# A change to a kernel

A Trainium2 kernel in raw Bass. Each change is traced through the code before it is run; then its result is given, and at the end why.

## The inputs

The reference program's inputs, by name, type and shape:

~~~text
L0_attn_a_x: float32 [4, 2048, 256]
L0_attn_a_W: float32 [256, 256]
L0_attn_a_b: float32 [256]
L0_attn_b_Wq: float32 [1024, 256]
L0_attn_b_bq: float32 [1024]
L0_attn_b_Wk: float32 [1024, 256]
L0_attn_b_bk: float32 [1024]
L0_attn_b_Wv: float32 [1024, 256]
L0_attn_b_bv: float32 [1024]
L0_attn_b_Wo: float32 [256, 1024]
L0_attn_b_bo: float32 [256]
L0_ffn_W_r: float32 [256, 256]
L0_ffn_W_k: float32 [256, 256]
L0_ffn_W_v: float32 [256, 256]
L0_ffn_mu_r: float32 [256]
L0_ffn_mu_k: float32 [256]
~~~

## The kernel

This version passes the check below. Parts that the changes do not touch are left out, as marked.

~~~python
from contextlib import ExitStack
import concourse.bass as bass
import numpy as np
from concourse import mybir
F32 = mybir.dt.float32
F32R = mybir.dt.float32r
F16 = mybir.dt.float16
BF16 = mybir.dt.bfloat16
U32 = mybir.dt.uint32
ALU = mybir.AluOpType
ACT = mybir.ActivationFunctionType
AX = mybir.AxisListType
P = 128
BATCH, SEQ, C = 4, 2048, 256
NBLK = BATCH * SEQ // P
BPB = SEQ // P
CK = C // P
EPS = 1e-5
HEADS, HD = 16, 64
QKV = HEADS * HD
GROUP = 4
NG = HEADS // GROUP
SCALE = 1.0 / float(np.sqrt(HD))
MASKED = -1e30
W_TOP = 2.0**4
O_TOP = 2.0**10
S_LEAST = 2.0**-16
O_LEAST = 2.0**-40
BIAS_SHARE = 2.0**-8
EXPONENT = 0x7F800000
class Need:
    def __init__(self, eng):
        self.eng = eng
    def __call__(self, sem, count):
        if not isinstance(count, int) or count > 0:
            self.eng.wait_ge(sem, count)
def identity(nc, pool, tile, made, n=1):
    nc.gpsimd.memset(tile[:, :], 0.0).then_inc(made, 1)
    pool.wait_ge(made, n)
    nc.gpsimd.affine_select(out=tile[:, :], in_=tile[:, :], compare_op=ALU.not_equal, fill=1.0,
                            base=0, pattern=[[-1, P]], channel_multiplier=1).then_inc(made, 1)
def ffn_constants(nc, stack):
    def sb(what, shape, dt=F32):
        return stack.enter_context(nc.sbuf_tensor(f"ffn_{what}", shape, dt))
    return (sb("w_h", [P, 2, CK, C], F32R), sb("w_l", [P, 2, CK, C], F32R), sb("w_v", [P, CK, C]),
            sb("mu", [P, 2, CK]), sb("mu_rest", [P, 2, CK]), sb("ident", [P, P]))
def ffn_phase(nc, sems, name, x_in, x_out, tiles, weights=None, value=None, side=None):
    CB = 4
    N = CB * P
    CHUNKS = NBLK // CB
    CPB = CHUNKS // BATCH
    SLOTS = 6
    AHEAD = 4
    R, K = 0, 1
    HIGH, LOW = 0, 1
    TERMS = ((HIGH, HIGH), (LOW, HIGH), (HIGH, LOW))
    RUN = range(-AHEAD, CHUNKS + 3)
    BEHIND_NTH = {(R, 1): 0, (K, 1): 1, (R, 0): 2, (K, 0): 3}
    BEHIND_LAST = (3, 1)
    MIX_NTH = {(K, 1): 0, (K, 0): 1, (R, 0): 2, (R, 1): 3}
    MIX_LAST = {K: 1, R: 3}
    MIXED_LAST = (2, 3)
    MATRIX_NTH = {K: 0, R: 1}
    def sem(what):
        return sems.enter_context(nc.semaphore(f"{name}_{what}"))
    def done(c, nth=0, of=1):
        return of * c + nth + 1
    def last_first(c, h):
        return done(c, 1 - h, 2)
    def in_turn(c, h):
        return done(c, h, 2)
    def real(c):
        return 0 <= c < CHUNKS
    with ExitStack() as mem:
        def sb(what, shape, dt=F32):
            return mem.enter_context(nc.sbuf_tensor(f"{name}_{what}", shape, dt))
        def bank(what):
            return mem.enter_context(nc.psum_tensor(f"{name}_{what}", [P, 2, 512], F32))
        x = sb("x", [P, SLOTS, CB, C])
        xn = sb("xn", [P, 2, CB, C])
        stats = sb("stats", [P, 2, CB, 6])
        mv = sb("mv", [P, 2, CB, 2])
        veps = sb("veps", [P, 2, CB])
        rstd = sb("rstd", [P, 2, CB])
        shift = sb("shift", [P, 2, CB])
        power = sb("power", [P, CB])
        eps = sb("eps", [P, CB])
        zero = sb("zero", [P, 2, CK, 1])
        behind = sb("behind", [P, 2, CK, 2 * N + 1])
        mix = sb("mix", [P, 2, CK, N])
# ... lines 91 to 96 left out
        w_h, w_l, w_v, mu, mu_rest, ident = tiles
        WR, WK = range(2)
        t_ps = bank("t_ps")
        k_ps = bank("k_ps")
        r_ps = bank("r_ps")
        v_ps = bank("v_ps")
# ... lines 103 to 119 left out
        low_made = sem("low_made")
        k_done = sem("k_done")
        relu_made = sem("relu_made")
        act_made = sem("act_made")
        r_done = sem("r_done")
        gate_made = sem("gate_made")
        v_done = sem("v_done")
        gated_made = sem("gated_made")
        x_made = sem("x_made")
        READY = 3 if weights is None else 5
        if weights is not None:
            w_raw = sb("w_raw", [P, 2, CK, C])
            consts = sem("consts")
            rest_made = sem("rest_made")
        if value is not None:
            value_wt, value_b = value
            wa = sb("wa", [P, CK, C])
            ba = sb("ba", [P, C])
            vb = sb("vb", [P, BATCH, C])
            value_in = sem("value_in")
            wa_in = sem("wa_in")
            va_stats = sem("va_stats")
            va_mv = sem("va_mv")
            va_veps = sem("va_veps")
            va_rstd = sem("va_rstd")
            va_xn = sem("va_xn")
            va_t = sem("va_t")
            va_xt = sem("va_xt")
            va_done = sem("va_done")
            vb_made = sem("vb_made")
        def loads(c):
            return 32 * (c // SLOTS) + 16
        def stores(c):
            return 32 * (c // SLOTS) + 32
        def chunk(ap, c):
            return ap[:, c * CB:(c + 1) * CB, :]
        def halved(tile, c, h):
            return tile[:, c % SLOTS, 2 * h:2 * h + 2, :].rearrange("p a c -> p (a c)")
        block = mem.enter_context(nc.Block())
        @block.sync
        def _(sp):
            need = Need(sp)
            if value is not None:
                sp.dma_start(xn[:, 0, :, :], x_in[1, 0:NBLK:BPB, :].partition_broadcast(P)).then_inc(value_in, 16)
            def fetch(c):
                if real(c):
                    need(moved[c % SLOTS], stores(c - SLOTS))
                    sp.dma_start(x[:, c % SLOTS, :, :], chunk(x_in, c)).then_inc(moved[c % SLOTS], 16)
            def store(c):
                if real(c):
                    sp.wait_ge(x_made, in_turn(c, 1))
                    sp.dma_start(chunk(x_out, c), x[:, c % SLOTS, :, :]).then_inc(moved[c % SLOTS], 16)
            for c in RUN:
                store(c - 1)
                fetch(c + AHEAD)
                if side is not None:
                    side.sync(sp, c)
            for c in range(CHUNKS - SLOTS, CHUNKS):
                sp.wait_ge(moved[c % SLOTS], stores(c))
        @block.gpsimd
        def _(pool):
            need = Need(pool)
            nc.gpsimd.memset(power[:, :], -0.5).then_inc(ready, 1)
            nc.gpsimd.memset(eps[:, :], EPS).then_inc(ready, 1)
            nc.gpsimd.memset(zero[:, :, :, :], 0.0).then_inc(ready, 1)
            if weights is not None:
                identity(nc, pool, ident, ready, 4)
            pool.wait_ge(ready, 3)
            if value is not None:
                pool.wait_ge(va_mv, 1)
                nc.gpsimd.tensor_tensor(veps[:, 1, :], mv[:, 1, :, 1], eps[:, :], ALU.add).then_inc(va_veps, 1)
                pool.wait_ge(va_veps, 1)
                nc.gpsimd.tensor_tensor(rstd[:, 1, :], veps[:, 1, :], power[:, :], ALU.pow).then_inc(va_rstd, 1)
            def std_of(c):
                if real(c):
                    pool.wait_ge(mv_made, c + 1)
                    need(xn_made, 2 * (c - 1))
                    nc.gpsimd.tensor_tensor(veps[:, c % 2, :], mv[:, c % 2, :, 1], eps[:, :],
                                            ALU.add).then_inc(veps_made, 1)
                    pool.wait_ge(veps_made, c + 1)
                    nc.gpsimd.tensor_tensor(rstd[:, c % 2, :], veps[:, c % 2, :], power[:, :],
                                            ALU.pow).then_inc(rstd_made, 1)
            def add_gated(c, h):
                if real(c):
                    pool.wait_ge(gated_made, in_turn(c, h))
                    nc.gpsimd.tensor_tensor(halved(x, c, h), halved(x, c, h), gated[:, c % 2, h, :],
                                            ALU.add).then_inc(x_made, 1)
            for c in RUN:
                add_gated(c - 2, 1)
                std_of(c + 2)
                add_gated(c - 1, 0)
        @block.vector
        def _(dve):
            need = Need(dve)
            if value is not None:
                dve.wait_ge(value_in, 16)
                for j in range(CB):
                    last = nc.vector.bn_stats(stats[:, 1, j, :], xn[:, 0, j, :])
                last.then_inc(va_stats, 1)
                dve.wait_ge(va_stats, 1)
                for j in range(CB):
                    last = nc.vector.bn_aggr(mv[:, 1, j, :], stats[:, 1, j, :])
                last.then_inc(va_mv, 1)
                dve.wait_ge(va_rstd, 1)
                for j in range(CB):
                    last = nc.vector.tensor_scalar(xn[:, 0, j, :], xn[:, 0, j, :], mv[:, 1, j, 0:1],
                                                   rstd[:, 1, j:j + 1], ALU.subtract, ALU.mult)
                last.then_inc(va_xn, 1)
            if weights is not None:
                dve.wait_ge(consts, 16 * 4)
                nc.vector.tensor_scalar(mu_rest[:, :, :], mu[:, :, :], -1.0, 1.0, ALU.mult, ALU.add).then_inc(rest_made, 1)
                dve.wait_ge(w_high, 1)
                nc.vector.tensor_tensor(w_l[:, :, :, :], w_raw[:, :, :, :], w_h[:, :, :, :].bitcast(F32),
                                        ALU.subtract).then_inc(w_low, 1)
            if value is not None:
                for b in range(BATCH):
                    dve.wait_ge(va_done, b + 1)
                    nc.vector.tensor_tensor(vb[:, b, :], (k_ps, v_ps)[b // 2][:, b % 2, 0:C],
                                            ba[:, :], ALU.add).then_inc(vb_made, 1)
            def take(c):
                if value is not None and real(c):
                    dve.wait_ge(moved[c % SLOTS], loads(c))
                    dve.wait_ge(vb_made, c // CPB + 1)
                    row = vb[:, c // CPB, :].unsqueeze(1).broadcast_to([P, CB, C])
                    nc.vector.tensor_tensor(x[:, c % SLOTS, :, :], x[:, c % SLOTS, :, :], row,
                                            ALU.add).then_inc(valued, 1)
            def moments(c):
                if real(c):
                    if value is not None:
                        dve.wait_ge(valued, c + 1)
                    else:
                        dve.wait_ge(moved[c % SLOTS], loads(c))
                    need(shift_made, c - 1)
                    for j in range(CB):
                        last = nc.vector.bn_stats(stats[:, c % 2, j, :], x[:, c % SLOTS, j, :])
                    last.then_inc(stats_made, 1)
# ... lines 256 to 260 left out
            def shift_of(c):
                if real(c):
                    dve.wait_ge(rstd_made, c + 1)
                    need(xn_made, 2 * (c - 1))
                    nc.vector.scalar_tensor_tensor(shift[:, c % 2, :], mv[:, c % 2, :, 0], -1.0, rstd[:, c % 2, :],
                                                   ALU.mult, ALU.mult).then_inc(shift_made, 1)
            def mixed(c, m, k):
                if real(c):
                    dve.wait_ge(behind_made, done(c, BEHIND_LAST[k], 4))
                    dve.wait_ge(edge_made, c // 2 + 1)
                    need(high_made, done(c - 1, MATRIX_NTH[m], 2))
                    need(low_made, done(c - 1, MATRIX_NTH[m], 2))
                    at = c % 2 * N
                    nc.vector.scalar_tensor_tensor(mix[:, m, k, :], t_ps[:, k, :], mu[:, m, k:k + 1],
                                                   behind[:, m, k, at:at + N], ALU.mult,
                                                   ALU.add).then_inc(mix_made, 1)
            def low_of(c, m):
                if real(c):
                    dve.wait_ge(high_made, done(c, MATRIX_NTH[m], 2))
                    need((r_done, k_done)[m], done(c - 2, 1, 2))
                    nc.vector.tensor_tensor(mix_l[:, c % 2, m, :, :], mix[:, m, :, :],
                                            mix_h[:, c % 2, m, :, :].bitcast(F32),
                                            ALU.subtract).then_inc(low_made, 1)
            def gate_value(c, h):
                if real(c):
                    dve.wait_ge(gate_made, last_first(c, h))
                    dve.wait_ge(v_done, in_turn(c, h))
                    need(x_made, in_turn(c - 2, h))
                    nc.vector.tensor_tensor(gated[:, c % 2, h, :], v_ps[:, h, :], gate[:, c % 2, h, :],
                                            ALU.mult).then_inc(gated_made, 1)
            for c in RUN:
                low_of(c, K)
                gate_value(c - 2, 1)
                moments(c + 2)
                low_of(c, R)
                mixed(c + 1, K, 1)
                gate_value(c - 1, 0)
                shift_of(c + 2)
                take(c + 3)
                mixed(c + 1, K, 0)
                mixed(c + 1, R, 0)
                mixed(c + 1, R, 1)
                if side is not None:
                    side.vector(dve, c)
        @block.scalar
        def _(act_e):
            need = Need(act_e)
            if value is not None:
                act_e.dma_start(wa[:, :, :], value_wt.rearrange("(k p) c -> p k c", p=P)).then_inc(wa_in, 16)
                act_e.dma_start(ba[:, :], value_b.partition_broadcast(P)).then_inc(wa_in, 16)
            if weights is not None:
                wr_t, wk_t, wv_t, mu_r, mu_k = weights
                for w, ap in ((WR, wr_t), (WK, wk_t)):
                    act_e.dma_start(w_raw[:, w, :, :], ap.rearrange("(k p) c -> p k c", p=P)).then_inc(consts, 16)
                act_e.dma_start(mu[:, R, :], mu_r).then_inc(consts, 16)
                act_e.dma_start(mu[:, K, :], mu_k).then_inc(consts, 16)
                act_e.dma_start(w_v[:, :, :], wv_t.rearrange("(k p) c -> p k c", p=P)).then_inc(wv_in, 16)
                act_e.wait_ge(consts, 16 * 4)
                nc.scalar.activation(w_h[:, :, :, :], w_raw[:, :, :, :], ACT.Copy).then_inc(w_high, 1)
            if value is not None:
                act_e.wait_ge(va_t, BATCH)
                for b in range(BATCH):
                    nc.scalar.activation(mix[:, b // 2, :, (b % 2) * P:(b % 2 + 1) * P],
                                         t_ps[:, :, b * P:(b + 1) * P], ACT.Copy).then_inc(va_xt, 1)
            if weights is not None:
                act_e.wait_ge(rest_made, 1)
            def edge(c):
                if real(c) and c % 2 == 0:
                    need(mix_made, done(c - 2, 3, 4))
                    if c % CPB == 0:
                        act_e.wait_ge(ready, 3)
                        nc.scalar.activation(behind[:, :, :, 0:1], zero[:, :, :, :], ACT.Copy).then_inc(edge_made, 1)
                    else:
                        act_e.wait_ge(behind_made, done(c - 1, 3, 4))
                        nc.scalar.activation(behind[:, :, :, 0:1], behind[:, :, :, 2 * N:2 * N + 1],
                                             ACT.Copy).then_inc(edge_made, 1)
            def behind_of(c, m, k):
                if real(c):
                    act_e.wait_ge(t_done, last_first(c, k))
                    need(mix_made, done(c - 2, MIX_NTH[m, k], 4))
                    if c % 2 == 1:
                        act_e.wait_ge(edge_made, c // 2 + 1)
                    at = c % 2 * N + 1
                    nc.scalar.activation(behind[:, m, k, at:at + N], t_ps[:, k, :], ACT.Copy,
                                         scale=mu_rest[:, m, k:k + 1]).then_inc(behind_made, 1)
            def high_of(c, m):
                if real(c):
                    act_e.wait_ge(mix_made, done(c, MIX_LAST[m], 4))
                    need((r_done, k_done)[m], done(c - 2, 1, 2))
                    nc.scalar.activation(mix_h[:, c % 2, m, :, :], mix[:, m, :, :], ACT.Copy).then_inc(high_made, 1)
            def normalize(c, part):
                if real(c):
                    act_e.wait_ge(shift_made, c + 1)
                    need(t_done, last_first(c - 2, 0))
                    if value is not None and c == 0:
                        act_e.wait_ge(va_t, BATCH)
                    for j in (2 * part, 2 * part + 1):
                        last = nc.scalar.activation(xn[:, c % 2, j, :], x[:, c % SLOTS, j, :], ACT.Identity,
                                                    bias=shift[:, c % 2, j:j + 1], scale=rstd[:, c % 2, j:j + 1])
                    last.then_inc(xn_made, 1)
            def relu_of(c, m):
                if real(c):
                    act_e.wait_ge(k_done, done(c, m, 2))
                    need(act_made, in_turn(c - 1, m))
                    nc.scalar.activation(relu[:, m, :], k_ps[:, m, :], ACT.Relu).then_inc(relu_made, 1)
            def square_of(c, m):
                if real(c):
                    act_e.wait_ge(relu_made, done(c, m, 2))
                    need(v_done, in_turn(c - 2, 1))
                    nc.scalar.activation(act[:, c % 2, m, :], relu[:, m, :], ACT.Square).then_inc(act_made, 1)
            def sigmoid_of(c, h):
                if real(c):
                    act_e.wait_ge(r_done, last_first(c, h))
                    need(gated_made, in_turn(c - 2, h))
                    nc.scalar.activation(gate[:, c % 2, h, :], r_ps[:, h, :], ACT.Sigmoid).then_inc(gate_made, 1)
            for c in RUN:
                normalize(c + 2, 0)
# ... lines 378 to 389 left out
                square_of(c + 1, 0)
                square_of(c + 1, 1)
                if side is not None:
                    side.scalar(act_e, c)
        @block.tensor
        def _(pe):
            need = Need(pe)
            w_parts = (w_h, w_l)
            if weights is not None:
                pe.wait_ge(ready, READY)
            if value is not None:
                pe.wait_ge(va_xn, 1)
                for b in range(BATCH):
                    for k in range(CK):
                        last = nc.tensor.transpose(t_ps[:, k, b * P:(b + 1) * P],
                                                   xn[:, 0, b, k * P:(k + 1) * P], ident[:, :])
                    last.then_inc(va_t, 1)
                pe.wait_ge(va_xt, BATCH)
                pe.wait_ge(wa_in, 32)
                for b in range(BATCH):
                    for k in range(CK):
                        last = nc.tensor.matmul((k_ps, v_ps)[b // 2][:, b % 2, 0:C],
                                                mix[:, b // 2, k, (b % 2) * P:(b % 2 + 1) * P], wa[:, k, :],
                                                start=k == 0, stop=k == CK - 1)
                    last.then_inc(va_done, 1)
            def transposes(c, k):
                if real(c):
                    pe.wait_ge(xn_made, 2 * (c + 1))
                    need(mix_made, done(c - 1, MIXED_LAST[k], 4))
                    for j in range(CB):
                        last = nc.tensor.transpose(t_ps[:, k, j * P:(j + 1) * P],
                                                   xn[:, c % 2, j, k * P:(k + 1) * P], ident[:, :])
                    last.then_inc(t_done, 1)
            def keys_of(c, m):
                if real(c):
                    pe.wait_ge(low_made, done(c, MATRIX_NTH[K], 2))
                    need(relu_made, done(c - 1, m, 2))
                    if weights is not None and c == 0:
                        pe.wait_ge(w_low, 1)
                        pe.wait_ge(vb_made, BATCH)
                    for n, (wp, xp) in enumerate(TERMS):
                        for k in range(CK):
# ... lines 432 to 470 left out
class Prepared:
    QN, KN, VN, ON = range(4)
    def __init__(self, nc, sems, held, wq_t, wk_t, wv_t, wo_t, bq, bk):
        def sb(what, shape, dt=F32):
            return held.enter_context(nc.sbuf_tensor(f"pre_{what}", shape, dt))
        def sem(what):
            return sems.enter_context(nc.semaphore(f"pre_{what}"))
# ... lines 478 to 491 left out
        self.w_up = sb("w_up", [P, 4])
        self.s_scale = sb("s_scale", [P, 1])
        self.o_down = sb("o_down", [P, 1])
        self.spill = nc.dram_tensor("w_max_of_partitions", (P, 4), F32, kind="Internal").ap()
        self.raw_in = sem("raw_in")
        self.w_maxed = sem("w_maxed")
        self.spilled = sem("spilled")
        self.all_in = sem("all_in")
        self.chain = sem("chain")
        self.w_upped = sem("w_upped")
        self.w_high = sem("w_high")
        self.w_low = sem("w_low")
    SPILL_AT, SCALE_AT = 3, 5
    CAST_AT = (6, 8, 10, 12)
    def sync(self, sp, c):
        if c == 0:
            for n, ap in enumerate(self.sources):
                sp.dma_start(self.raw[:, n, :].rearrange("p (k c) -> p k c", k=ap.shape[0] // P),
                             ap.rearrange("(k p) c -> p k c", p=P)).then_inc(self.raw_in, 16)
            for n, ap in enumerate(self.bias_sources):
                sp.dma_start(self.bias[:, n, :], ap).then_inc(self.raw_in, 16)
        if c == self.SPILL_AT:
            sp.wait_ge(self.w_maxed, 1)
            sp.dma_start(self.spill, self.w_max[:, :]).then_inc(self.spilled, 16)
        if c == self.SPILL_AT + 1:
            sp.wait_ge(self.spilled, 16)
            sp.dma_start(self.w_all[:, :], self.spill.rearrange("p n -> (p n)").partition_broadcast(P))\
                .then_inc(self.all_in, 16)
    def target(self, n):
        if n == self.ON:
            return (self.wo_h[:, :, :].rearrange("p a c -> p (a c)"), self.wo_l[:, :, :].rearrange("p a c -> p (a c)"),
                    self.raw[:, n, :])
        cols = slice(n * QKV, (n + 1) * QKV)
        return (self.w_h[:, :, cols], self.w_l[:, :, cols], self.raw[:, n, :].rearrange("p (k c) -> p k c", k=CK))
    def vector(self, dve, c):
        nc = self.nc
        if c in (1, 2):
            dve.wait_ge(self.raw_in, 16 * 6)
            for n in (2 * c - 2, 2 * c - 1):
                nc.vector.tensor_reduce(self.w_max[:, n:n + 1], self.raw[:, n, :], AX.X, ALU.max,
                                        apply_absolute_value=True)
        if c == 2:
            nc.vector.tensor_reduce(self.b_max[:, :], self.bias[:, :, :], AX.X, ALU.max,
                                    apply_absolute_value=True).then_inc(self.chain, 1)
            dve.wait_ge(self.chain, 1)
            nc.vector.scalar_tensor_tensor(self.w_max[:, 0:2], self.b_max[:, :], BIAS_SHARE, self.w_max[:, 0:2],
                                           ALU.mult, ALU.max).then_inc(self.w_maxed, 1)
        if c == self.SCALE_AT:
            w_pow, w_up = self.w_pow, self.w_up
            dve.wait_ge(self.all_in, 16)
            nc.vector.tensor_reduce(self.w_top[:, :], self.w_all[:, :].rearrange("p (q n) -> p n q", n=4), AX.X,
                                    ALU.max).then_inc(self.chain, 1)
            dve.wait_ge(self.chain, 2)
            nc.vector.tensor_scalar(w_pow[:, :].bitcast(U32), self.w_top[:, :].bitcast(U32), EXPONENT, None,
                                    ALU.bitwise_and).then_inc(self.chain, 1)
            dve.wait_ge(self.chain, 3)
            nc.vector.tensor_scalar(w_pow[:, 0:2], w_pow[:, 0:2], S_LEAST, 1.0 / W_TOP, ALU.max, ALU.mult)
            nc.vector.tensor_scalar(w_pow[:, 2:3], w_pow[:, 2:3], O_LEAST, 1.0 / W_TOP, ALU.max, ALU.mult)
            nc.vector.tensor_scalar(w_pow[:, 3:4], w_pow[:, 3:4], O_LEAST, 1.0 / O_TOP, ALU.max,
                                    ALU.mult).then_inc(self.chain, 1)
            dve.wait_ge(self.chain, 4)
            nc.vector.reciprocal(w_up[:, :], w_pow[:, :]).then_inc(self.w_upped, 1)
            dve.wait_ge(self.w_upped, 1)
            nc.vector.tensor_scalar(self.bias[:, 0, :], self.bias[:, 0, :], w_up[:, 0:1], None, ALU.mult)
            nc.vector.tensor_scalar(self.bias[:, 1, :], self.bias[:, 1, :], w_up[:, 1:2], None, ALU.mult)
            nc.vector.scalar_tensor_tensor(self.s_scale[:, :], w_pow[:, 0:1], -SCALE, w_pow[:, 1:2], ALU.mult, ALU.mult)
            nc.vector.tensor_tensor(self.o_down[:, :], w_pow[:, 2:3], w_pow[:, 3:4], ALU.mult)
        if c - 1 in self.CAST_AT:
            n = self.CAST_AT.index(c - 1)
            high, low, raw = self.target(n)
            dve.wait_ge(self.w_high, n + 1)
            nc.vector.scalar_tensor_tensor(low, raw, w_up_of(self, n), high, ALU.mult,
                                           ALU.subtract).then_inc(self.w_low, 1)
    def scalar(self, act, c):
        if c in self.CAST_AT:
            n = self.CAST_AT.index(c)
            high, low, raw = self.target(n)
            act.wait_ge(self.w_upped, 1)
            self.nc.scalar.activation(high, raw, ACT.Copy, scale=w_up_of(self, n)).then_inc(self.w_high, 1)
def w_up_of(prepared, n):
    return prepared.w_up[:, n:n + 1]
def attention_phase(nc, sems, x_in, x_out, pre, bv, bo, cos, sin):
    SB = 4
    NS = NBLK // SB
    SPB = SEQ // (SB * P)
    STEPS = NS * NG
    WCOLS = QKV // P
    VE = HD + 1
    HI, LO = 0, 1
    TERMS = ((HI, HI), (HI, LO), (LO, HI))
    QC, KC, VC = 0, QKV, 2 * QKV
    SLOTS = NG + 2 * SB
    HB = 4
    def sem(what):
        return sems.enter_context(nc.semaphore(f"at_{what}"))
    with ExitStack() as mem:
        def sb(what, shape, dt=F32):
            return mem.enter_context(nc.sbuf_tensor(f"at_{what}", shape, dt))
        def pb(what, shape):
            return mem.enter_context(nc.psum_tensor(f"at_{what}", shape, F32))
# ... lines 592 to 603 left out
        stats = sb("stats", [P, SB, 6])
        mv = sb("mv", [P, SB, 2])
        veps = sb("veps", [P, SB])
        rstd = sb("rstd", [P, SB])
        shift = sb("shift", [P, SB])
        power = sb("power", [P, SB])
        eps = sb("eps", [P, SB])
# ... lines 611 to 678 left out
        MADE = 10
        OUT_BIAS_MADE = 11
        block = mem.enter_context(nc.Block())
        STEPS_RUN = range(-2 * NG, STEPS + 6)
        def step(t):
            return 0 <= t < STEPS
        def big(S):
            return 0 <= S < NS
        def turned(n):
            return 16 * (n // 2 + 1)
        def xt_ready(S):
            return 16 * (S // 2 + 1)
        def tab_ready(S):
            return 32 * (S // 2 + 1)
        def own(t, b):
            return NG + SB * (t % 2) + b
        @block.sync
        def _(sp):
            need = Need(sp)
            sp.dma_start(bv_cols[:, :], bv).then_inc(const_in, 16)
            sp.dma_start(out_bias[:, :], bo.partition_broadcast(P)).then_inc(const_in, 16)
            def turn_p(t, b):
                if step(t):
                    n = 4 * t + b
                    sp.wait_ge(p_low, n + 1)
                    need(pv_done, n - 1)
                    sp.dma_start(pt[:, n % 2, :, :, :, :].rearrange("p e h s t -> p (e h s) t"),
                                 halves[:, n % HB, :, :, :].rearrange("p e h k -> p (e h k)"),
                                 transpose=True).then_inc(pt_in[n % 2], 16)
            def turn_context(t):
                if step(t):
                    sp.wait_ge(ct_low, t + 1)
                    need(o_done, SB * (t // NG - 1))
                    sp.dma_start(ct[:, t // NG % 2, t % NG, :, :, :, :].rearrange("p e b a t -> p (e b a) t"),
                                 c_halves[:, :, :, :].rearrange("p e b c -> p (e b c)"),
                                 transpose=True).then_inc(ct_in, 16)
            def turn_x(S):
                if big(S):
                    sp.wait_ge(x_low, S + 1)
                    need(v_done[1], NG * (S - 1))
                    sp.dma_start(xt[:, S % 2, :, :, :, :].rearrange("p e b k t -> p (e b k) t"),
                                 x_halves[:, :, :, :].rearrange("p e b c -> p (e b c)"),
                                 transpose=True).then_inc(xt_in[S % 2], 16)
            def load_x(S):
                if big(S):
                    need(x_low, S)
                    sp.dma_start(x_ln[:, :, :], x_in[:, SB * S:SB * (S + 1), :]).then_inc(ln_in, 16)
            def load_tables(S):
                if big(S):
                    for n in range(4):
                        need(q_made[n], NG * (S - 1))
                        need(k_made[n], NG * (S - 1))
                    at = SB * P * (S % SPB)
                    for e, table in enumerate((cos, sin)):
                        sp.dma_start(tables[:, S % 2, e, :], table[:, at:at + SB * P]).then_inc(tab_in[S % 2], 16)
            def load_residual(i):
                if step(i):
                    need(stored[i % 2], 16 * (i // 2))
                    sp.dma_start(x_res[:, i % 2, :], x_in[:, i, :]).then_inc(res_in[i % 2], 16)
            def store(i):
                if step(i):
                    sp.wait_ge(x_made, i + 1)
                    sp.dma_start(x_out[:, i, :], x_res[:, i % 2, :]).then_inc(stored[i % 2], 16)
# ... lines 742 to 757 left out
            for r in range(2):
                sp.wait_ge(stored[r], 16 * NBLK // 2)
        @block.gpsimd
        def _(pool):
            need = Need(pool)
            nc.gpsimd.memset(power[:, :], -0.5)
            nc.gpsimd.memset(eps[:, :], EPS).then_inc(made, 1)
            nc.gpsimd.memset(masks[:, :, :], 0.0).then_inc(made, 1)
            nc.gpsimd.memset(rows[:, :], 0.0).then_inc(made, 1)
            pool.wait_ge(made, 3)
            nc.gpsimd.memset(masks[:, 0, 0:P], MASKED).then_inc(made, 1)
            past = dict(compare_op=ALU.is_ge, fill=MASKED, base=0, pattern=[[1, P]], channel_multiplier=-1)
            until = dict(compare_op=ALU.is_ge, fill=MASKED, base=0, pattern=[[-1, P]], channel_multiplier=1)
            for kind, half, rule in ((0, 1, until), (1, 0, past), (1, 1, until)):
                part = masks[:, kind, half * P:(half + 1) * P]
                nc.gpsimd.affine_select(out=part, in_=part, **rule).then_inc(made, 1)
            nc.gpsimd.memset(kt[:, :, 0:NG, :], 0.0).then_inc(made, 1)
            nc.gpsimd.memset(v_h[:, 0:NG, :, 0:HD], 0.0)
            nc.gpsimd.memset(v_h[:, :, :, HD:VE], 1.0).then_inc(made, 1)
            nc.gpsimd.memset(v_l[:, 0:NG, :, :], 0.0).then_inc(made, 1)
            def key_product(t, n):
                if step(t):
                    r = t // NG % 2
                    pool.wait_ge(tab_in[r], tab_ready(t // NG))
                    pool.wait_ge(k_copied, t + 1)
                    need(k_roped[n // 2], t)
                    nc.gpsimd.tensor_tensor(k_by[:, n, :], k_first[:, :], tables[:, r, n // 3, :],
                                            ALU.mult).then_inc(k_made[n], 1)
            def query_product(t, n):
                if step(t):
                    r = t // NG % 2
                    pool.wait_ge(tab_in[r], tab_ready(t // NG))
                    pool.wait_ge(q_copied, t + 1)
                    need(q_roped[n // 2], t)
                    nc.gpsimd.tensor_tensor(q_by[:, n, :], q_first[:, :], tables[:, r, n // 3, :],
                                            ALU.mult).then_inc(q_made[n], 1)
            def key(t, half):
                if step(t):
                    pool.wait_ge(k_made[2 * half], t + 1)
                    pool.wait_ge(k_made[2 * half + 1], t + 1)
                    need(s_done, 2 * t - 2)
                    need(k_carried, t - 1)
                    nc.gpsimd.tensor_tensor(kt[:, half, own(t, 0):own(t, 0) + SB, :].rearrange("p s t -> p (s t)"),
                                            k_by[:, 2 * half, :], k_by[:, 2 * half + 1, :],
                                            (ALU.subtract, ALU.add)[half]).then_inc(k_roped[half], 1)
            def query(t, half):
                if step(t):
                    pool.wait_ge(q_made[2 * half], t + 1)
                    pool.wait_ge(q_made[2 * half + 1], t + 1)
                    need(s_done, 2 * t - 2)
                    nc.gpsimd.tensor_tensor(qt[:, t % 2, half, :], q_by[:, 2 * half, :], q_by[:, 2 * half + 1, :],
                                            (ALU.subtract, ALU.add)[half]).then_inc(q_roped[half], 1)
            def inverse_std(S):
                if big(S):
                    pool.wait_ge(mv_made, 2 * (S + 1))
                    need(xn_made, S)
                    nc.gpsimd.tensor_tensor(veps[:, :], mv[:, :, 1], eps[:, :], ALU.add).then_inc(veps_made, 1)
                    pool.wait_ge(veps_made, S + 1)
                    nc.gpsimd.tensor_tensor(rstd[:, :], veps[:, :], power[:, :], ALU.pow).then_inc(rstd_made, 1)
            def after_p_low(t, b):
                if step(t):
                    pool.wait_ge(p_low, 4 * t + b + 1)
            def context_low(t):
                if step(t):
                    pool.wait_ge(ct_high, t + 1)
                    nc.gpsimd.tensor_tensor(c_halves[:, 1, :, :], ctx[:, t % 2, :, :], c_halves[:, 0, :, :],
                                            ALU.subtract).then_inc(ct_low, 1)
            for t in STEPS_RUN:
                S, g = divmod(t, NG)
# ... lines 827 to 841 left out
        def _(dve):
# ... lines 843 to 846 left out
            dve.wait_ge(ob_done, 1)
            nc.vector.tensor_tensor(out_bias[:, :], c_ps[:, 0:C], out_bias[:, :], ALU.add).then_inc(out_bias_made, 1)
            dve.wait_ge(out_bias_made, 1)
            nc.vector.tensor_scalar(out_bias[:, :], out_bias[:, :], pre.w_up[:, 2:3], pre.w_up[:, 3:4], ALU.mult,
                                    ALU.mult).then_inc(out_bias_made, 1)
            dve.wait_ge(out_bias_made, 2)
            nc.vector.tensor_copy(bias_parts[:, :], out_bias[:, :]).then_inc(out_bias_made, 1)
            dve.wait_ge(out_bias_made, 3)
            nc.vector.tensor_tensor(out_bias[:, :], out_bias[:, :], bias_parts[:, :],
                                    ALU.subtract).then_inc(out_bias_made, 1)
            dve.wait_ge(out_bias_made, 4)
            nc.vector.tensor_copy(bias_parts[32:64, :], out_bias[32:64, :]).then_inc(out_bias_made, 1)
            nc.vector.tensor_copy(bias_parts[64:P, :], out_bias[64:P, :]).then_inc(out_bias_made, 1)
            dve.wait_ge(out_bias_made, 6)
            nc.vector.tensor_tensor(out_bias[64:P, :], out_bias[64:P, :], bias_parts[64:P, :],
                                    ALU.subtract).then_inc(out_bias_made, 1)
            dve.wait_ge(out_bias_made, 7)
            nc.vector.tensor_copy(bias_parts[64:P, :], out_bias[64:P, :]).then_inc(out_bias_made, 1)
# ... lines 865 to 879 left out
            def p_low_of(t, b):
                if step(t):
                    n = 4 * t + b
                    dve.wait_ge(p_high, n + 1)
                    nc.vector.tensor_tensor(halves[:, n % HB, 1, :, :], prob[:, n % 2, :, :], halves[:, n % HB, 0, :, :],
                                            ALU.subtract).then_inc(p_low, 1)
            def context(t, b):
                if step(t):
# ... lines 888 to 893 left out
                    nc.vector.tensor_tensor(ctx[:, t % 2, b, :].rearrange("p (h d) -> p h d", d=HD),
                                            src[:, :, 0:HD], inv[:, :, :].broadcast_to([P, GROUP, HD]),
                                            ALU.mult).then_inc(ctx_made, 1)
            def moments(S, part):
                if big(S):
# ... lines 899 to 907 left out
            def shift_of(S):
                if big(S):
                    dve.wait_ge(rstd_made, S + 1)
                    need(xn_made, S)
                    nc.vector.scalar_tensor_tensor(shift[:, :], mv[:, :, 0], -1.0, rstd[:, :], ALU.mult,
                                                   ALU.mult).then_inc(shift_made, 1)
            def x_low_of(S):
                if big(S):
                    dve.wait_ge(x_high, S + 1)
                    nc.vector.tensor_tensor(x_halves[:, 1, :, :], x_ln[:, :, :], x_halves[:, 0, :, :],
                                            ALU.subtract).then_inc(x_low, 1)
            def residual(i):
                if step(i):
                    dve.wait_ge(o_done, i + 1)
                    dve.wait_ge(res_in[i % 2], 16 * (i // 2 + 1))
                    nc.vector.scalar_tensor_tensor(x_res[:, i % 2, :], o_ps[:, 0:C], pre.o_down[:, :],
                                                   x_res[:, i % 2, :], ALU.mult, ALU.add).then_inc(x_made, 1)
            def v_low_of(t, half):
                if step(t):
                    dve.wait_ge(v_high[half], t + 1)
                    at = own(t, 2 * half)
                    nc.vector.tensor_tensor(v_l[:, at:at + 2, :, :],
                                            pr_ps[:, half, :].rearrange("p (b h d) -> p b h d", b=2, d=HD),
                                            v_h[:, at:at + 2, :, 0:HD], ALU.subtract).then_inc(v_low[half], 1)
            def key_product(t, n):
                if step(t):
                    r, g = t // NG % 2, t % NG
                    dve.wait_ge(tab_in[r], tab_ready(t // NG))
                    dve.wait_ge(k_done[1], t + 1)
                    need(k_roped[n // 2], t)
                    nc.vector.scalar_tensor_tensor(k_by[:, n, :], pr_ps[:, 1, :], bias[:, 1, 2 * g + 1:2 * g + 2],
                                                   tables[:, r, n % 2, :], ALU.add, ALU.mult).then_inc(k_made[n], 1)
            def query_product(t, n):
                if step(t):
                    r, g = t // NG % 2, t % NG
                    dve.wait_ge(tab_in[r], tab_ready(t // NG))
                    dve.wait_ge(q_done[1], t + 1)
                    need(q_roped[n // 2], t)
                    nc.vector.scalar_tensor_tensor(q_by[:, n, :], pr_ps[:, 1, :], bias[:, 0, 2 * g + 1:2 * g + 2],
                                                   tables[:, r, n % 2, :], ALU.add, ALU.mult).then_inc(q_made[n], 1)
            for t in STEPS_RUN:
                S, g = divmod(t, NG)
# ... lines 950 to 977 left out
        def _(act):
            need = Need(act)
            def exponentials(t, b):
                if step(t):
                    n = 4 * t + b
                    act.wait_ge(top_made, n + 1)
                    for h in range(GROUP):
                        last = nc.scalar.activation(prob[:, n % 2, h, :], prob[:, n % 2, h, :], ACT.Exp,
                                                    bias=top[:, n % 2, h:h + 1], scale=-1.0)
                    last.then_inc(p_made, 1)
            def p_high_of(t, b):
                if step(t):
                    n = 4 * t + b
                    act.wait_ge(p_made, n + 1)
                    need(pt_in[n % 2], turned(n - HB))
                    nc.scalar.activation(halves[:, n % HB, 0, :, :], prob[:, n % 2, :, :], ACT.Copy)\
                        .then_inc(p_high, 1)
            def v_high_of(t, half):
                if step(t):
# ... lines 997 to 1000 left out
                    nc.scalar.activation(v_h[:, at:at + 2, :, 0:HD],
                                         pr_ps[:, half, :].rearrange("p (b h d) -> p b h d", b=2, d=HD),
                                         ACT.Copy).then_inc(v_high[half], 1)
            def carry_keys(t):
                if step(t):
                    act.wait_ge(k_roped[0], t + 1)
                    act.wait_ge(k_roped[1], t + 1)
                    act.wait_ge(s_done, 2 * t + 1)
                    nc.scalar.activation(kt[:, :, t % NG, :], kt[:, :, own(t, SB - 1), :], ACT.Copy)\
                        .then_inc(k_carried, 1)
            def carry_values(t):
                if step(t):
                    act.wait_ge(v_low[1], t + 1)
                    act.wait_ge(pv_done, 4 * t + 1)
                    nc.scalar.activation(v_h[:, t % NG, :, :], v_h[:, own(t, SB - 1), :, :], ACT.Copy)
                    nc.scalar.activation(v_l[:, t % NG, :, :], v_l[:, own(t, SB - 1), :, :], ACT.Copy)\
                        .then_inc(v_carried, 1)
            def context_high(t):
                if step(t):
                    act.wait_ge(ctx_made, 4 * t + 4)
                    need(ct_in, 16 * t)
                    nc.scalar.activation(c_halves[:, 0, :, :], ctx[:, t % 2, :, :], ACT.Copy).then_inc(ct_high, 1)
            def key_copy(t):
                if step(t):
                    g = t % NG
                    act.wait_ge(k_done[0], t + 1)
                    need(k_made[0], t)
                    need(k_made[3], t)
                    nc.scalar.activation(k_first[:, :], pr_ps[:, 0, :], ACT.Identity,
                                         bias=bias[:, 1, 2 * g:2 * g + 1]).then_inc(k_copied, 1)
# ... lines 1031 to 1038 left out
            def normalize(S):
                if big(S):
                    act.wait_ge(shift_made, S + 1)
                    for blk in range(SB):
                        last = nc.scalar.activation(x_ln[:, blk, :], x_ln[:, blk, :], ACT.Identity,
                                                    bias=shift[:, blk:blk + 1], scale=rstd[:, blk:blk + 1])
                    last.then_inc(xn_made, 1)
            def x_high_of(S):
                if big(S):
                    act.wait_ge(xn_made, S + 1)
                    need(xt_in[(S - 1) % 2], xt_ready(S - 1))
                    nc.scalar.activation(x_halves[:, 0, :, :], x_ln[:, :, :], ACT.Copy).then_inc(x_high, 1)
            for t in STEPS_RUN:
                S, g = divmod(t, NG)
# ... lines 1053 to 1105 left out
            def keys_of(t, half):
                if step(t):
                    r = t // NG % 2
                    pe.wait_ge(xt_in[r], xt_ready(t // NG))
                    need(v_low[half], t)
                    project(r, KC + t % NG * 2 * P, half, k_done[half])
# ... lines 1112 to 1185 left out
def build(nc, x, wa_t, ba, wq_t, bq, wk_t, bk, wv_t, bv, wo_t, bo, wr_t, wkk_t, wvv_t, mu_r, mu_k, cos, sin, out):
    x1 = nc.dram_tensor("x_after_ffn", (P, NBLK, C), F32, kind="Internal").ap()
    x2 = nc.dram_tensor("x_after_attention", (P, NBLK, C), F32, kind="Internal").ap()
# ... lines 1189 to 1196 left out
def rope_tables():
    freq = (1.0 / np.power(np.float32(10000.0), np.arange(0, HD, 2, dtype=np.float32) / np.float32(HD))).astype(np.float32)
    angle = np.arange(SEQ, dtype=np.float32)[:, None] * freq[None, :]
    lay = lambda a: np.ascontiguousarray(np.tile(a.astype(np.float32).T, (GROUP, 1)))
    return lay(np.cos(angle)), lay(np.sin(angle))
def by_halves(w):
    return w.reshape((NG, GROUP, 2, HD // 2) + w.shape[1:]).swapaxes(1, 2).reshape(w.shape)
def kernel(**inputs):
# ... lines 1205 to 1223 left out
    args = [nc.dram_tensor(f"in_{n}", v.shape, _mybir.dt.from_np(v.dtype), kind="ExternalInput").ap()
            for n, v in arrays.items()]
    out = nc.dram_tensor("out_x", (P, NBLK, C), _mybir.dt.float32, kind="ExternalOutput").ap()
# ... lines 1227 to 1231 left out
~~~

## The check

Each version is built for the chip and then run in the instruction-level simulator with its race detector on. The run must end, and the outputs must be finite and agree with the reference within bounds. A version can fail by a data race, a semaphore race, a deadlock, NaN or inf, wrong values, a read of memory that it has not written, or a refusal by the build. The simulator fills memory that was never written with NaN and refuses most reads of bytes that still belong to an earlier tile.

## Change 1, to the kernel above

~~~diff
--- before.py
+++ after.py
@@ -129,13 +129,18 @@
         READY = 3 if weights is None else 5
         if weights is not None:
             w_raw = sb("w_raw", [P, 2, CK, C])
-            consts = sem("consts")
+            w_in = sem("w_in")
+            mu_in = sem("mu_in")
             rest_made = sem("rest_made")
         if value is not None:
             value_wt, value_b = value
             wa = sb("wa", [P, CK, C])
             ba = sb("ba", [P, C])
             vb = sb("vb", [P, BATCH, C])
+            va = sb("va", [BATCH, C])
+            va_moments = sb("va_moments", [BATCH, 6])
+            va_mean = sb("va_mean", [BATCH, 2])
+            va_stds = sb("va_stds", [BATCH, 2])
             value_in = sem("value_in")
             wa_in = sem("wa_in")
             va_stats = sem("va_stats")
@@ -160,7 +165,7 @@
         def _(sp):
             need = Need(sp)
             if value is not None:
-                sp.dma_start(xn[:, 0, :, :], x_in[1, 0:NBLK:BPB, :].partition_broadcast(P)).then_inc(value_in, 16)
+                sp.dma_start(va[:, :], x_in[1, 0:NBLK:BPB, :]).then_inc(value_in, 16)
             def fetch(c):
                 if real(c):
                     need(moved[c % SLOTS], stores(c - SLOTS))
@@ -187,9 +192,10 @@
             pool.wait_ge(ready, 3)
             if value is not None:
                 pool.wait_ge(va_mv, 1)
-                nc.gpsimd.tensor_tensor(veps[:, 1, :], mv[:, 1, :, 1], eps[:, :], ALU.add).then_inc(va_veps, 1)
+                nc.gpsimd.tensor_tensor(va_stds[:, 0:1], va_mean[:, 1:2], eps[0:BATCH, 0:1], ALU.add).then_inc(va_veps, 1)
                 pool.wait_ge(va_veps, 1)
-                nc.gpsimd.tensor_tensor(rstd[:, 1, :], veps[:, 1, :], power[:, :], ALU.pow).then_inc(va_rstd, 1)
+                nc.gpsimd.tensor_tensor(va_stds[:, 1:2], va_stds[:, 0:1], power[0:BATCH, 0:1],
+                                        ALU.pow).then_inc(va_rstd, 1)
             def std_of(c):
                 if real(c):
                     pool.wait_ge(mv_made, c + 1)
@@ -213,29 +219,24 @@
             need = Need(dve)
             if value is not None:
                 dve.wait_ge(value_in, 16)
-                for j in range(CB):
-                    last = nc.vector.bn_stats(stats[:, 1, j, :], xn[:, 0, j, :])
-                last.then_inc(va_stats, 1)
+                nc.vector.bn_stats(va_moments[:, :], va[:, :]).then_inc(va_stats, 1)
                 dve.wait_ge(va_stats, 1)
-                for j in range(CB):
-                    last = nc.vector.bn_aggr(mv[:, 1, j, :], stats[:, 1, j, :])
-                last.then_inc(va_mv, 1)
+                nc.vector.bn_aggr(va_mean[:, :], va_moments[:, :]).then_inc(va_mv, 1)
                 dve.wait_ge(va_rstd, 1)
-                for j in range(CB):
-                    last = nc.vector.tensor_scalar(xn[:, 0, j, :], xn[:, 0, j, :], mv[:, 1, j, 0:1],
-                                                   rstd[:, 1, j:j + 1], ALU.subtract, ALU.mult)
-                last.then_inc(va_xn, 1)
+                nc.vector.tensor_scalar(va[:, :], va[:, :], va_mean[:, 0:1], va_stds[:, 1:2], ALU.subtract,
+                                        ALU.mult).then_inc(va_xn, 1)
+            def value_of(b):
+                dve.wait_ge(va_done, b + 1)
+                nc.vector.tensor_tensor(vb[:, b, :], (v_ps, r_ps)[b // 2][:, b % 2, 0:C], ba[:, :],
+                                        ALU.add).then_inc(vb_made, 1)
             if weights is not None:
-                dve.wait_ge(consts, 16 * 4)
+                dve.wait_ge(mu_in, 32)
                 nc.vector.tensor_scalar(mu_rest[:, :, :], mu[:, :, :], -1.0, 1.0, ALU.mult, ALU.add).then_inc(rest_made, 1)
                 dve.wait_ge(w_high, 1)
                 nc.vector.tensor_tensor(w_l[:, :, :, :], w_raw[:, :, :, :], w_h[:, :, :, :].bitcast(F32),
                                         ALU.subtract).then_inc(w_low, 1)
             if value is not None:
-                for b in range(BATCH):
-                    dve.wait_ge(va_done, b + 1)
-                    nc.vector.tensor_tensor(vb[:, b, :], (k_ps, v_ps)[b // 2][:, b % 2, 0:C],
-                                            ba[:, :], ALU.add).then_inc(vb_made, 1)
+                value_of(0)
             def take(c):
                 if value is not None and real(c):
                     dve.wait_ge(moved[c % SLOTS], loads(c))
@@ -300,6 +301,9 @@
                 mixed(c + 1, K, 0)
                 mixed(c + 1, R, 0)
                 mixed(c + 1, R, 1)
+                if value is not None and c == -2:
+                    for b in range(1, BATCH):
+                        value_of(b)
                 if side is not None:
                     side.vector(dve, c)
         @block.scalar
@@ -307,21 +311,24 @@
             need = Need(act_e)
             if value is not None:
                 act_e.dma_start(wa[:, :, :], value_wt.rearrange("(k p) c -> p k c", p=P)).then_inc(wa_in, 16)
+            if weights is not None:
+                wr_t, wk_t, wv_t, mu_r, mu_k = weights
+                act_e.dma_start(mu[:, R, :], mu_r).then_inc(mu_in, 16)
+                act_e.dma_start(mu[:, K, :], mu_k).then_inc(mu_in, 16)
+            if value is not None:
                 act_e.dma_start(ba[:, :], value_b.partition_broadcast(P)).then_inc(wa_in, 16)
             if weights is not None:
-                wr_t, wk_t, wv_t, mu_r, mu_k = weights
                 for w, ap in ((WR, wr_t), (WK, wk_t)):
-                    act_e.dma_start(w_raw[:, w, :, :], ap.rearrange("(k p) c -> p k c", p=P)).then_inc(consts, 16)
-                act_e.dma_start(mu[:, R, :], mu_r).then_inc(consts, 16)
-                act_e.dma_start(mu[:, K, :], mu_k).then_inc(consts, 16)
+                    act_e.dma_start(w_raw[:, w, :, :], ap.rearrange("(k p) c -> p k c", p=P)).then_inc(w_in, 16)
                 act_e.dma_start(w_v[:, :, :], wv_t.rearrange("(k p) c -> p k c", p=P)).then_inc(wv_in, 16)
-                act_e.wait_ge(consts, 16 * 4)
+            if value is not None:
+                act_e.wait_ge(va_t, 1)
+                nc.scalar.activation(mix[:, 0, :, :].rearrange("p k (b t) -> p k b t", b=BATCH),
+                                     t_ps[:, :, 0:BATCH].unsqueeze(3).broadcast_to([P, CK, BATCH, P]),
+                                     ACT.Copy).then_inc(va_xt, 1)
+            if weights is not None:
+                act_e.wait_ge(w_in, 32)
                 nc.scalar.activation(w_h[:, :, :, :], w_raw[:, :, :, :], ACT.Copy).then_inc(w_high, 1)
-            if value is not None:
-                act_e.wait_ge(va_t, BATCH)
-                for b in range(BATCH):
-                    nc.scalar.activation(mix[:, b // 2, :, (b % 2) * P:(b % 2 + 1) * P],
-                                         t_ps[:, :, b * P:(b + 1) * P], ACT.Copy).then_inc(va_xt, 1)
             if weights is not None:
                 act_e.wait_ge(rest_made, 1)
             def edge(c):
@@ -353,7 +360,7 @@
                     act_e.wait_ge(shift_made, c + 1)
                     need(t_done, last_first(c - 2, 0))
                     if value is not None and c == 0:
-                        act_e.wait_ge(va_t, BATCH)
+                        act_e.wait_ge(va_t, 1)
                     for j in (2 * part, 2 * part + 1):
                         last = nc.scalar.activation(xn[:, c % 2, j, :], x[:, c % SLOTS, j, :], ACT.Identity,
                                                     bias=shift[:, c % 2, j:j + 1], scale=rstd[:, c % 2, j:j + 1])
@@ -399,17 +406,15 @@
                 pe.wait_ge(ready, READY)
             if value is not None:
                 pe.wait_ge(va_xn, 1)
-                for b in range(BATCH):
-                    for k in range(CK):
-                        last = nc.tensor.transpose(t_ps[:, k, b * P:(b + 1) * P],
-                                                   xn[:, 0, b, k * P:(k + 1) * P], ident[:, :])
-                    last.then_inc(va_t, 1)
-                pe.wait_ge(va_xt, BATCH)
+                for k in range(CK):
+                    last = nc.tensor.transpose(t_ps[:, k, 0:BATCH], va[:, k * P:(k + 1) * P], ident[0:BATCH, 0:BATCH])
+                last.then_inc(va_t, 1)
+                pe.wait_ge(va_xt, 1)
                 pe.wait_ge(wa_in, 32)
                 for b in range(BATCH):
                     for k in range(CK):
-                        last = nc.tensor.matmul((k_ps, v_ps)[b // 2][:, b % 2, 0:C],
-                                                mix[:, b // 2, k, (b % 2) * P:(b % 2 + 1) * P], wa[:, k, :],
+                        last = nc.tensor.matmul((v_ps, r_ps)[b // 2][:, b % 2, 0:C],
+                                                mix[:, 0, k, b * P:(b + 1) * P], wa[:, k, :],
                                                 start=k == 0, stop=k == CK - 1)
                     last.then_inc(va_done, 1)
             def transposes(c, k):
@@ -501,10 +506,10 @@
         self.w_upped = sem("w_upped")
         self.w_high = sem("w_high")
         self.w_low = sem("w_low")
-    SPILL_AT, SCALE_AT = 3, 5
-    CAST_AT = (6, 8, 10, 12)
+    SPILL_AT, SCALE_AT = 4, 6
+    CAST_AT = (7, 9, 11, 13)
     def sync(self, sp, c):
-        if c == 0:
+        if c == 1:
             for n, ap in enumerate(self.sources):
                 sp.dma_start(self.raw[:, n, :].rearrange("p (k c) -> p k c", k=ap.shape[0] // P),
                              ap.rearrange("(k p) c -> p k c", p=P)).then_inc(self.raw_in, 16)
@@ -525,9 +530,9 @@
         return (self.w_h[:, :, cols], self.w_l[:, :, cols], self.raw[:, n, :].rearrange("p (k c) -> p k c", k=CK))
     def vector(self, dve, c):
         nc = self.nc
-        if c in (1, 2):
+        if c in (2, 3):
             dve.wait_ge(self.raw_in, 16 * 6)
-            for n in (2 * c - 2, 2 * c - 1):
+            for n in (2 * c - 4, 2 * c - 3):
                 nc.vector.tensor_reduce(self.w_max[:, n:n + 1], self.raw[:, n, :], AX.X, ALU.max,
                                         apply_absolute_value=True)
         if c == 2:
~~~

### Trace

1. The hunks, in order.
- a. `consts` is split into `w_in` and `mu_in`; small tiles `va`, `va_moments`, `va_mean`, `va_stds` are added on 4 partitions.
- b. Sync loads `va` [4, 256] instead of a broadcast into `xn`.
- c. GpSimd forms `va_stds` from `va_mean`, `eps`, `power`.
- d. VectorE normalises `va`; `value_of(b)` reads `v_ps`/`r_ps`; only `value_of(0)` stays in the prologue; `mu_rest` waits on `mu_in`.
- e. `value_of(1..3)` runs at the end of trip c == -2.
- f. ScalarE: DMAs reordered, one broadcast copy from `t_ps` into `mix[:, 0]`, then `w_h` behind `w_in`.
- g. `normalize` waits for `va_t` 1.
- h. TensorE: two transposes into `t_ps[:, k, 0:4]`, matmuls into `v_ps`/`r_ps`.
- i. `Prepared`: raw load at c == 1, `SPILL_AT` 4, `SCALE_AT` 6, `CAST_AT` one later.
- j. `Prepared.vector`: the `w_max` reduces move to c in (2, 3); the `if c == 2:` block below stays.

2. Semaphore counts. `mu_in` gets two DMAs, 32, and `dve.wait_ge(mu_in, 32)` is the full count. `w_in` gets two, and `act_e.wait_ge(w_in, 32)` is full. `wa_in` gets `wa` and `ba`, waited at 32 by TensorE. `value_in` has one DMA, waited at 16. `va_t` and `va_xt` now get one increment each, and every printed wait asks for 1. No wait can be met by a partial set.

3. Do the readers that lost `consts` still see their data? `w_l` reads `w_raw` after `w_high`, which ScalarE raises after `w_in` 32. `value_of(b)` reads `ba` after `va_done`, which follows `wa_in` 32 on TensorE. ScalarE reads `mu_rest` after `rest_made`. `mixed` reads `mu` on VectorE, after its own `mu_in` wait. All four are covered.

4. Prologue chain and shapes. `va` is loaded, then `bn_stats` → `va_stats`, `bn_aggr` → `va_mv`, GpSimd add → `va_veps`, pow → `va_rstd`, `tensor_scalar` → `va_xn`. Each read of a new tile follows its write through a wait. GpSimd touches SBUF only, partitions 0 to 3. The transposes take [4, 128] and give [128, 4] fp32 in PSUM. The copy reads `t_ps[:, :, 0:4]`, exactly the written columns, as [128, 2, 4, 128]; `mix[:, 0]` is [128, 2, 512] with 512 = 4 × 128. The partition stays in dim 0. The stationary operand `mix[:, 0, k, b*128:(b+1)*128]` holds row b repeated, so each output partition gets batch b's value. b = 0, 1 land in the two banks of `v_ps`, b = 2, 3 in those of `r_ps`; `value_of(0)` reads bank 0 of `v_ps` while TensorE writes other banks.

5. Can deferring `value_of(1..3)` deadlock? `take(c + 3)` runs `take(0)` at c = -3 and `take(1)` at c = -2; CPB = 16 / 4 = 4, so both need `vb_made` 1, given by `value_of(0)`. `take(4)` at c = 1 needs 2, long since given. `keys_of(0, m)` waits for `vb_made` 4, reached at the end of trip -2. That trip holds `moments(0)`, `shift_of(0)` and `take(1)`, which depend on loads and GpSimd's `std_of(0)`, not on keys. The cycle does not form.

6. Are `v_ps` and `r_ps` overwritten before the deferred reads? The loop's matmuls into them (`receptance`, `values`) and TensorE's loop order are left out. From the printed lines: `low_of(0, R)` comes at c = 0 on VectorE, after trip -2, so any chunk-0 matmul gated by `low_made` follows `vb_made` 4 in issue order, and `pe.wait_ge(vb_made, BATCH)` orders whatever TensorE issues after `keys_of(0)`. Nothing printed shows a fault. The first loop write of `mix` is `mixed(0, K, 1)` at c = -1, behind the `va_done` 4 wait of `value_of(3)`, so the value matmuls have finished reading it. `transposes(0)` rewrites `t_ps` after `pe.wait_ge(va_xt, 1)`.

7. `Prepared.vector` by hand. Before: c = 1 reduced n = 0, 1; c = 2 reduced n = 2, 3, then the `b_max` reduce, `dve.wait_ge(self.chain, 1)`, and the `scalar_tensor_tensor` that raises `w_maxed`. The increment thus came last, after all four columns. After: c = 2 gives n = (0, 1), then the unchanged `if c == 2:` block. The update of `w_max[:, 0:2]` reads columns 0 and 1, written earlier on the same queue and ahead of the `chain` wait, so its own inputs exist. It then raises `w_maxed` to 1. At c = 3, n = (2, 3): `tensor_reduce(self.w_max[:, 2:3], ...)` and `w_max[:, 3:4]` are written after that increment, and neither carries a `then_inc`.

8. The reader. At sync trip c == 4: `sp.wait_ge(self.w_maxed, 1)`, then `sp.dma_start(self.spill, self.w_max[:, :])`, all four columns. `w_maxed` covers VectorE only up to `side.vector(dve, 2)`. Does another wait on the sync queue close the gap? In trip 4, before `side.sync`, come `store(3)` and `fetch(8)`. `store(3)` waits for `x_made` at `in_turn(3, 1)` = 8. The eighth increment is `add_gated(3, 1)`, GpSimd trip 5, which waits for `gated_made` at 8. The eighth of those is `gate_value(3, 1)`, which VectorE runs as `gate_value(c - 2, 1)` in trip c = 5. The order of increments agrees: trip 1 gives (0, 0), trip 2 gives (0, 1) then (1, 0), so (3, 1) is number 8.

9. That changes the suspicion of step 7. `side.vector(dve, 3)` stands at the end of VectorE trip 3, ahead of all of trips 4 and 5 on the same queue. The Trainium skill, "PSUM — Partial Sum Buffer", states that the VectorE queue is strict FIFO. The chain is: reduces at trip 3, `gate_value(3, 1)` → `gated_made` 8 → `add_gated(3, 1)` → `x_made` 8 → `store(3)` wait → spill DMA. Many VectorE instructions and waits lie between, and the increment fires at completion of a later instruction of that engine. Columns 2 and 3 are written before the spill reads them. The gap is closed by `sp.wait_ge(x_made, in_turn(c, 1))`.

10. Does the later raw load block anything? `side.sync(sp, 1)` follows `store(0)`, which needs `gate_value(0, 1)`, early in VectorE trip 2. VectorE waits for `raw_in` 96 only at the end of trip 2, so the load has been issued. The spill is at sync trip 4 and the reload at 5, after `store(4)`, needing `gate_value(4, 1)` early in VectorE trip 6; `all_in` is waited at the end of trip 6. No cycle. `chain` counts are unchanged.

11. The last casts. RUN ends at 18. ScalarE casts at c = 7, 9, 11, 13 behind `w_upped`, raised at VectorE trip 6; VectorE follows at 8, 10, 12, 14 behind `w_high` n + 1. All fall inside RUN.

12. Weighing. No printed line gives a certain fault. The riskiest new access is the spill of `w_max[:, 2:4]`, whose writers no longer precede `w_maxed`; it is ordered through `x_made` 8 in `store(3)`. Second is the stride-0 PSUM read in the ScalarE copy, on which the Trainium skill does not say. The version is expected to pass.

Verdict before the run: it passes the check (chance of passing: 77 in 100).

### Result

The version passed the check. It also gave the right result on a Trainium2 chip.

## Why change 1 passed

A near version failed with a data race:

~~~text
PsumBankConflict: PSUM bank conflict (core 0): DVE READ(f1_v_ps) and the earlier PE WRITE(f1_v_ps) both use PSUM bank 6, partitions 0-31, and nothing orders them: the earlier instruction is PE instruction #6 and engine DVE is only synchronized with PE instructions through #4.
Prior Instruction I-1914 :  PE Matmult out=[dt.float32@f1_v_ps_set+256:[[1024, 128], [1, 256]]] in=[dt.float32@f1_wa_set+256:[[512, 128], [1, 256]], dt.float32@f1_mix_set+640:[[2048, 128], [1, 128]]] start_tensor_calc=False stop_tensor_calc=True tile_size=(128, 128) tile_position=(0, 0)  update:S[f1_va_done]++1
[cut]
~~~

From that version to this one:

~~~diff
--- before.py
+++ after.py
@@ -228,5 +228,5 @@
             def value_of(b):
                 dve.wait_ge(va_done, b + 1)
-                nc.vector.tensor_tensor(vb[:, b, :], v_ps[:, b // 2, b % 2 * C:(b % 2 + 1) * C], ba[:, :],
+                nc.vector.tensor_tensor(vb[:, b, :], (v_ps, r_ps)[b // 2][:, b % 2, 0:C], ba[:, :],
                                         ALU.add).then_inc(vb_made, 1)
             if weights is not None:
@@ -414,5 +414,5 @@
                 for b in range(BATCH):
                     for k in range(CK):
-                        last = nc.tensor.matmul(v_ps[:, b // 2, b % 2 * C:(b % 2 + 1) * C],
+                        last = nc.tensor.matmul((v_ps, r_ps)[b // 2][:, b % 2, 0:C],
                                                 mix[:, 0, k, b * P:(b + 1) * P], wa[:, k, :],
                                                 start=k == 0, stop=k == CK - 1)
~~~

The easiest place to break was the PSUM layout of the four value results. `bank` allocates `[P, 2, 512]` fp32, so the middle index picks one 2 KiB bank. With `(v_ps, r_ps)[b // 2][:, b % 2, 0:C]` each b owns a bank. `value_of(0)` waits only for `va_done` 1 and reads `v_ps[:, 0]` while TensorE still writes b = 1 to 3 in three other banks.

The near version packed b = 0 and b = 1 into columns 0 to 255 and 256 to 511 of one bank, through `v_ps[:, b // 2, b % 2 * C:(b % 2 + 1) * C]`. The message names I-1914, a matmul with output `f1_v_ps_set+256` and input `f1_mix_set+640` (512 + 128: k = 1, b = 1). It is PE instruction #6, while VectorE was synchronized only through #4. The reader is likely `value_of(0)`.

The deciding rule is in the Trainium skill, "PSUM — Partial Sum Buffer": two engines on one bank and quadrant collide even on disjoint columns, giving an error status and mostly wrong reads. The message agrees; the near version on a chip is not run. The earlier kernel was protected the same way, by `(k_ps, v_ps)[b // 2][:, b % 2, 0:C]`.

The trace in hindsight. The forecast was right. Step 4 decided it: one bank per b, `value_of(0)` reading one bank while TensorE writes others. Step 12 ranked the spill of `w_max[:, 2:4]` first and omitted the bank split, which is what the near version broke. Step 7's suspicion was closed in steps 8 and 9 through `x_made` 8, and the count holds. Step 6 rested on left-out lines (`receptance`, `values`, TensorE's loop order); the pass settles it for the simulator. The broadcast PSUM read doubted in step 12 built, and the chip run gave the right result.

To carry over. When matmul results are moved to new PSUM slices and a reader waits for only the first result, work out the bank of each slice: a read may overlap later matmuls only where they write another bank or quadrant, disjoint columns not being enough.
